# Prefetch of the residual input tiles for the feed-forward phase: buffers, load semaphores and the first two loads move into the attention phase

A Trainium2 kernel in raw Bass, reviewed for correctness before it was run.

## The reference

~~~python
import numpy as np
import jax
import jax.numpy as jnp
def _softmax(x, axis=-1):
    return jax.nn.softmax(x, axis=axis)
def _gelu(x):
    return jax.nn.gelu(x, approximate=True)
def _silu(x):
    return jax.nn.silu(x)
def _sigmoid(x):
    return jax.nn.sigmoid(x)
def _layernorm(x, axis=-1, eps=1e-05):
    m = jnp.mean(x, axis=axis, keepdims=True)
    v = jnp.var(x, axis=axis, keepdims=True)
    return (x - m) / jnp.sqrt(v + eps)
def _scatter_add(tgt, idx, src, axis=0):
    return tgt.at[idx].add(src)
def _segment_sum(src, seg, n):
    return jax.ops.segment_sum(src, seg, n)
kernel_name = 'mk_pixart_resid_d1_seqx_r8_e0ad9f'
def setup_inputs(seed: int=0):
    np.random.seed(seed)
    _w = jnp.asarray
    def _rec_inputs():
        import jax
        import jax.numpy as jnp
        _rk = jax.random.key(seed)
        x = -0.0002928 + 1 * jax.random.normal(jax.random.fold_in(_rk, 1), (64, 64, 128), jnp.float32)
        _lenS = 64 - jax.random.randint(jax.random.fold_in(_rk, 7), (64,), 0, max(1, 64 // 4) + 1, jnp.int32)
        _lenS2 = 64 - jax.random.randint(jax.random.fold_in(_rk, 8), (64,), 0, max(1, 64 // 4) + 1, jnp.int32)
        cond_1024 = 0.000887014 + 1.03683 * jax.random.normal(jax.random.fold_in(_rk, 11), (64, 128), jnp.float32)
        _ctx_1024P = jax.random.normal(jax.random.fold_in(_rk, 12), (64, 16, 128), jnp.float32)
        _ctx_1024c = jax.random.dirichlet(jax.random.fold_in(_rk, 512), 0.3 * jnp.ones((16,), jnp.float32), (64, 64))
        _ctx_1024t = jnp.einsum('bsk,bkd->bsd', _ctx_1024c, _ctx_1024P)
        _ctx_1024t = _ctx_1024t * jax.lax.rsqrt(jnp.mean(jnp.square(_ctx_1024t)) + 1e-12) * 0.953939
        ctx_1024 = -0.000761806 + 0.999296 * (_ctx_1024t + 0.3 * jax.random.normal(jax.random.fold_in(_rk, 612), (64, 64, 128), jnp.float32))
        return (x, cond_1024, ctx_1024)
    x, cond_1024, ctx_1024 = _rec_inputs()
    def _L0_xcond_setup():
        import jax, jax.numpy as jnp
        import numpy as np
        import math
        B, S, CTX, D, H, DH = (2, 256, 32, 128, 16, 64)
        INNER = H * DH
        DFF = 4 * D
        def layernorm(x, eps=1e-05):
            m = jnp.mean(x, axis=-1, keepdims=True)
            v = jnp.var(x, axis=-1, keepdims=True)
            return (x - m) * jax.lax.rsqrt(v + eps)
        def adaln(x, t, w, b):
            emb = t @ w + b
            scale, shift = jnp.split(emb, 2, axis=-1)
            return layernorm(x) * (1.0 + scale) + shift
        def mha(xq, ctx, wq, wk, wv, wo, bo):
            b, sq, _ = xq.shape
            sk = ctx.shape[1]
            q = (xq @ wq).reshape(b, sq, H, DH).transpose(0, 2, 1, 3)
            k = (ctx @ wk).reshape(b, sk, H, DH).transpose(0, 2, 1, 3)
            v = (ctx @ wv).reshape(b, sk, H, DH).transpose(0, 2, 1, 3)
            scores = jnp.einsum('bhqd,bhkd->bhqk', q, k) / math.sqrt(DH)
            attn = jax.nn.softmax(scores, axis=-1)
            out = jnp.einsum('bhqk,bhkd->bhqd', attn, v)
            out = out.transpose(0, 2, 1, 3).reshape(b, sq, INNER)
            return out @ wo + bo
        def glu_ff(x, w1, b1, w2, b2):
            u = x @ w1 + b1
            a, gate = jnp.split(u, 2, axis=-1)
            return a * jax.nn.gelu(gate, approximate=False) @ w2 + b2
        key = jax.random.key(seed)
        ks = jax.random.split(key, 24)
        s = 1.0 / math.sqrt(D)
        def n(k, shape, scale=1.0):
            return jax.random.normal(k, shape, dtype=jnp.float32) * scale
        return {'x': n(ks[0], (B, S, D)), 't': n(ks[1], (B, 1, D)), 'context': n(ks[2], (B, CTX, D)), 'attn1_wq': n(ks[3], (D, INNER), s), 'attn1_wk': n(ks[4], (D, INNER), s), 'attn1_wv': n(ks[5], (D, INNER), s), 'attn1_wo': n(ks[6], (INNER, D), s), 'attn1_bo': n(ks[7], (D,), 0.01), 'attn2_wq': n(ks[8], (D, INNER), s), 'attn2_wk': n(ks[9], (D, INNER), s), 'attn2_wv': n(ks[10], (D, INNER), s), 'attn2_wo': n(ks[11], (INNER, D), s), 'attn2_bo': n(ks[12], (D,), 0.01), 'ff_w1': n(ks[13], (D, 2 * DFF), s), 'ff_b1': n(ks[14], (2 * DFF,), 0.01), 'ff_w2': n(ks[15], (DFF, D), 1.0 / math.sqrt(DFF)), 'ff_b2': n(ks[16], (D,), 0.01), 'norm1_w': n(ks[17], (D, 2 * D), s), 'norm1_b': n(ks[18], (2 * D,), 0.01), 'norm2_w': n(ks[19], (D, 2 * D), s), 'norm2_b': n(ks[20], (2 * D,), 0.01), 'norm3_w': n(ks[21], (D, 2 * D), s), 'norm3_b': n(ks[22], (2 * D,), 0.01)}
    _L0_xcond_all = _L0_xcond_setup()
    _L0_xcond_in = {k: v for k, v in _L0_xcond_all.items() if k in ('attn1_wq', 'attn1_wk', 'attn1_wv', 'attn1_wo', 'attn1_bo', 'attn2_wq', 'attn2_wk', 'attn2_wv', 'attn2_wo', 'attn2_bo', 'ff_w1', 'ff_b1', 'ff_w2', 'ff_b2', 'norm1_w', 'norm1_b', 'norm2_w', 'norm2_b', 'norm3_w', 'norm3_b')}
    del _L0_xcond_all
    def _L0_ffn_setup():
        import jax, jax.numpy as jnp
        import numpy as np
        HIDDEN = 128
        NUM_EXPERTS = 8
        TOP_K = 2
        key = jax.random.key(seed)
        k_x, k_r, k_w1, k_w2 = jax.random.split(key, 4)
        x = jax.random.normal(k_x, (4, 256, HIDDEN), dtype=jnp.float32)
        router_w = jax.random.normal(k_r, (NUM_EXPERTS, HIDDEN), dtype=jnp.float32) * HIDDEN ** (-0.5)
        w1 = jax.random.normal(k_w1, (NUM_EXPERTS, HIDDEN, 2 * HIDDEN), dtype=jnp.float32) * HIDDEN ** (-0.5)
        w2 = jax.random.normal(k_w2, (NUM_EXPERTS, 2 * HIDDEN, HIDDEN), dtype=jnp.float32) * (2 * HIDDEN) ** (-0.5)
        return {'x': x, 'router_w': router_w, 'w1': w1, 'w2': w2}
    _L0_ffn_all = _L0_ffn_setup()
    _L0_ffn_in = {k: v for k, v in _L0_ffn_all.items() if k in ('router_w', 'w1', 'w2')}
    del _L0_ffn_all
    return {'x': x, 'cond_1024': cond_1024, 'ctx_1024': ctx_1024, 'L0_xcond_attn1_wq': _L0_xcond_in['attn1_wq'], 'L0_xcond_attn1_wk': _L0_xcond_in['attn1_wk'], 'L0_xcond_attn1_wv': _L0_xcond_in['attn1_wv'], 'L0_xcond_attn1_wo': _L0_xcond_in['attn1_wo'], 'L0_xcond_attn1_bo': _L0_xcond_in['attn1_bo'], 'L0_xcond_attn2_wq': _L0_xcond_in['attn2_wq'], 'L0_xcond_attn2_wk': _L0_xcond_in['attn2_wk'], 'L0_xcond_attn2_wv': _L0_xcond_in['attn2_wv'], 'L0_xcond_attn2_wo': _L0_xcond_in['attn2_wo'], 'L0_xcond_attn2_bo': _L0_xcond_in['attn2_bo'], 'L0_xcond_ff_w1': _L0_xcond_in['ff_w1'], 'L0_xcond_ff_b1': _L0_xcond_in['ff_b1'], 'L0_xcond_ff_w2': _L0_xcond_in['ff_w2'], 'L0_xcond_ff_b2': _L0_xcond_in['ff_b2'], 'L0_xcond_norm1_w': _L0_xcond_in['norm1_w'], 'L0_xcond_norm1_b': _L0_xcond_in['norm1_b'], 'L0_xcond_norm2_w': _L0_xcond_in['norm2_w'], 'L0_xcond_norm2_b': _L0_xcond_in['norm2_b'], 'L0_xcond_norm3_w': _L0_xcond_in['norm3_w'], 'L0_xcond_norm3_b': _L0_xcond_in['norm3_b'], 'L0_ffn_router_w': _L0_ffn_in['router_w'], 'L0_ffn_w1': _L0_ffn_in['w1'], 'L0_ffn_w2': _L0_ffn_in['w2']}
def reference(x, cond_1024, ctx_1024, L0_xcond_attn1_wq, L0_xcond_attn1_wk, L0_xcond_attn1_wv, L0_xcond_attn1_wo, L0_xcond_attn1_bo, L0_xcond_attn2_wq, L0_xcond_attn2_wk, L0_xcond_attn2_wv, L0_xcond_attn2_wo, L0_xcond_attn2_bo, L0_xcond_ff_w1, L0_xcond_ff_b1, L0_xcond_ff_w2, L0_xcond_ff_b2, L0_xcond_norm1_w, L0_xcond_norm1_b, L0_xcond_norm2_w, L0_xcond_norm2_b, L0_xcond_norm3_w, L0_xcond_norm3_b, L0_ffn_router_w, L0_ffn_w1, L0_ffn_w2):
    import jax
    import jax.numpy as jnp
    def _L0_xcond_ref(x, t, context, attn1_wq, attn1_wk, attn1_wv, attn1_wo, attn1_bo, attn2_wq, attn2_wk, attn2_wv, attn2_wo, attn2_bo, ff_w1, ff_b1, ff_w2, ff_b2, norm1_w, norm1_b, norm2_w, norm2_b, norm3_w, norm3_b):
        import jax, jax.numpy as jnp
        import numpy as np
        import math
        B, S, CTX, D, H, DH = (2, 256, 32, 128, 16, 64)
        INNER = H * DH
        DFF = 4 * D
        def layernorm(x, eps=1e-05):
            m = jnp.mean(x, axis=-1, keepdims=True)
            v = jnp.var(x, axis=-1, keepdims=True)
            return (x - m) * jax.lax.rsqrt(v + eps)
        def adaln(x, t, w, b):
            emb = t @ w + b
            scale, shift = jnp.split(emb, 2, axis=-1)
            return layernorm(x) * (1.0 + scale) + shift
        def mha(xq, ctx, wq, wk, wv, wo, bo):
            b, sq, _ = xq.shape
            sk = ctx.shape[1]
            q = (xq @ wq).reshape(b, sq, H, DH).transpose(0, 2, 1, 3)
            k = (ctx @ wk).reshape(b, sk, H, DH).transpose(0, 2, 1, 3)
            v = (ctx @ wv).reshape(b, sk, H, DH).transpose(0, 2, 1, 3)
            scores = jnp.einsum('bhqd,bhkd->bhqk', q, k) / math.sqrt(DH)
            attn = jax.nn.softmax(scores, axis=-1)
            out = jnp.einsum('bhqk,bhkd->bhqd', attn, v)
            out = out.transpose(0, 2, 1, 3).reshape(b, sq, INNER)
            return out @ wo + bo
        def glu_ff(x, w1, b1, w2, b2):
            u = x @ w1 + b1
            a, gate = jnp.split(u, 2, axis=-1)
            return a * jax.nn.gelu(gate, approximate=False) @ w2 + b2
        h1 = adaln(x, t, norm1_w, norm1_b)
        x = mha(h1, h1, attn1_wq, attn1_wk, attn1_wv, attn1_wo, attn1_bo) + x
        h2 = adaln(x, t, norm2_w, norm2_b)
        x = mha(h2, context, attn2_wq, attn2_wk, attn2_wv, attn2_wo, attn2_bo) + x
        h3 = adaln(x, t, norm3_w, norm3_b)
        x = glu_ff(h3, ff_w1, ff_b1, ff_w2, ff_b2) + x
        return x
    def _L0_ffn_ref(x, router_w, w1, w2):
        import jax, jax.numpy as jnp
        import numpy as np
        HIDDEN = 128
        NUM_EXPERTS = 8
        TOP_K = 2
        bsz, seq, hidden = x.shape
        tokens = x.reshape(-1, hidden)
        logits = tokens @ router_w.T
        topk_vals, topk_idx = jax.lax.top_k(logits, TOP_K)
        weights = jax.nn.softmax(topk_vals, axis=-1)
        h = jnp.einsum('td,edf->etf', tokens, w1)
        h = jax.nn.gelu(h, approximate=False)
        out_all = jnp.einsum('etf,efd->etd', h, w2)
        out_ted = jnp.transpose(out_all, (1, 0, 2))
        gathered = jnp.take_along_axis(out_ted, topk_idx[:, :, None], axis=1)
        output = jnp.sum(weights[:, :, None] * gathered, axis=1)
        return output.reshape(bsz, seq, hidden)
    x = x + _L0_xcond_ref(_layernorm(x, axis=-1), cond_1024[:, None, :], ctx_1024, L0_xcond_attn1_wq, L0_xcond_attn1_wk, L0_xcond_attn1_wv, L0_xcond_attn1_wo, L0_xcond_attn1_bo, L0_xcond_attn2_wq, L0_xcond_attn2_wk, L0_xcond_attn2_wv, L0_xcond_attn2_wo, L0_xcond_attn2_bo, L0_xcond_ff_w1, L0_xcond_ff_b1, L0_xcond_ff_w2, L0_xcond_ff_b2, L0_xcond_norm1_w, L0_xcond_norm1_b, L0_xcond_norm2_w, L0_xcond_norm2_b, L0_xcond_norm3_w, L0_xcond_norm3_b)
    x = x + _L0_ffn_ref(_layernorm(x, axis=-1), L0_ffn_router_w, L0_ffn_w1, L0_ffn_w2)
    return x
_drawn_inputs = setup_inputs
def setup_inputs(seed=0):
    import zlib
    import numpy as np
    out = dict(_drawn_inputs(seed))
    spreads = {}
    factors = {'L0_xcond_attn1_bo': 8.0,
     'L0_xcond_attn2_bo': 23.744,
     'L0_xcond_ff_b1': 8.0,
     'L0_xcond_ff_b2': 25.795,
     'L0_xcond_norm1_b': 4.252,
     'L0_xcond_norm2_b': 8.0,
     'L0_xcond_norm3_b': 8.0}
    for name, (base, spread) in spreads.items():
        noise = np.random.default_rng([zlib.crc32(name.encode()), seed]).standard_normal(out[name].shape)
        drawn = base * np.exp(spread * noise) if base else spread * noise
        out[name] = jnp.asarray(drawn.astype(out[name].dtype))
    for name, factor in factors.items():
        out[name] = (out[name] * factor).astype(out[name].dtype)
    return out
~~~

## The kernel before

This version passed the check below.

Parts that the change does not touch are left out, as marked.

~~~python
from contextlib import ExitStack
import concourse.bass as bass
from concourse import mybir
F32 = mybir.dt.float32
F32R = mybir.dt.float32r
U32 = mybir.dt.uint32
ALU = mybir.AluOpType
ACT = mybir.ActivationFunctionType
AX_X = mybir.AxisListType.X
P = 128
BANK = 512
RING = 4
EPS = 1e-5
def landed(k, u):
    return (k - u) * 8 + 16
class Intake:
    def __init__(self, nc, ctx, name, sizes, mem, norm, bias, before, context=None, swaps=True):
        def sem(n):
            return ctx.enter_context(nc.semaphore(f"{name}_{n}"))
        self.nc, self.mem, self.norm, self.bias, self.before, self.context = nc, mem, norm, bias, before, context
        self.swaps = swaps
        self.S, self.D, self.GT, self.NB, self.NG = sizes["S"], sizes["D"], 4 * sizes["S"], 4, sizes["NG"]
# ... lines 23 to 36 left out
        self.s_swap = sem("swap")
    def load_context(self, sp, k, u):
        sp.dma_start(self.mem["c_in"][u][:],
                     self.context[bass.ds(k * 2, 2)].rearrange("t p d -> p t d")).then_inc(self.s_ctx[u], 16)
    def statistics(self, dve, k):
        nc, y, stats, mv = self.nc, self.mem["y"], self.mem["stats"], self.mem["mv"]
        for t in range(2):
            ins = nc.vector.bn_stats(stats[:, t, :], y[:, bass.ds(k * 2 + t, 1), :])
        if isinstance(k, int) and k == 0:
            ins.then_inc(self.s_stats0, 1)
# ... lines 47 to 60 left out
    def normalised(self, dve, k, u):
        nc, y, mv = self.nc, self.mem["y"], self.mem["mv"]
        dve.wait_ge(self.s_rstd, k + 1)
        for t in range(2):
            ins = nc.vector.tensor_scalar(self.z[u][:, t:t + 1, :], y[:, bass.ds(k * 2 + t, 1), :], mv[:, t, 0:1],
                                          self.mem["rstd"][:, t:t + 1], ALU.subtract, ALU.mult)
        ins.then_inc(self.s_z, 1)
        dve.wait_ge(self.s_z, k + 1)
        yk = y[:, bass.ds(k * 2, 2), :]
        nc.vector.tensor_tensor(yk, yk, self.bias.unsqueeze(1).to_broadcast([P, 2, self.D]), ALU.add).then_inc(self.s_yb, 1)
    def transpose_tokens(self, pe, k, u):
        nc, tps, ident, GT = self.nc, self.mem["tps"], self.mem["ident"], self.GT
        pe.wait_ge(self.s_z, k + 1)
        if self.context is not None:
            pe.wait_ge(self.s_ctx[u], landed(k, u))
        if not (isinstance(k, int) and k == 0):
            pe.wait_ge(self.s_hf, k)
# ... lines 78 to 85 left out
    def modulate(self, dve, k, u):
        nc, tps, S, NB, hT, sT = self.nc, self.mem["tps"], self.S, self.NB, self.hT[u], self.sT[u]
        s_hi, s_lo = self.mem["s_hi"][u], self.mem["s_lo"][u]
        dve.wait_ge(self.s_tps, k + 1)
        if self.context is not None:
            nc.vector.tensor_copy(sT[:], tps[:, self.GT:2 * self.GT])
        for b in range(NB):
            ins = nc.vector.tensor_scalar(hT[:, S * b:S * b + S], tps[:, S * b:S * b + S],
                                          self.mem["scale"][:, self.norm, bass.ds(k * NB + b, 1)],
                                          self.mem["shift"][:, self.norm, bass.ds(k * NB + b, 1)], ALU.mult, ALU.add)
        ins.then_inc(self.s_hf, 1)
        dve.wait_ge(self.s_hf, k + 1)
        nc.vector.tensor_copy(s_hi[:], sT[:]).then_inc(self.s_hi, 1)
        dve.wait_ge(self.s_hi, k + 1)
        nc.vector.tensor_tensor(s_lo[:], sT[:], s_hi[:].bitcast(F32), ALU.subtract).then_inc(self.s_h, 1)
    def swap(self, pool, k, u):
        nc, w_hi, w_lo = self.nc, self.mem["w_hi"][u], self.mem["w_lo"][u]
        pool.wait_ge(self.s_h, k + 1)
        whole, high = (a.rearrange("d (p b k) -> d p b k", p=2, b=2)
                       for a in (self.sT[u][:], self.mem["s_hi"][u][:].bitcast(F32)))
        for b in range(2):
            nc.gpsimd.tensor_tensor(w_lo[:, :, b, :], whole[:, :, 1 - b, :], high[:, :, 1 - b, :], ALU.subtract)
        for b in range(2):
            ins = nc.gpsimd.tensor_copy(w_hi[:, :, b, :], high[:, :, 1 - b, :])
        ins.then_inc(self.s_swap, 1)
class FeedForward:
    PIECE = 512
    def __init__(self, nc, ctx, sizes, mem, inputs, intake):
        def sb(n, shape, dt=F32):
            return ctx.enter_context(nc.sbuf_tensor(n, shape, dt))
        def sem(n):
            return ctx.enter_context(nc.semaphore(f"ff_{n}"))
        D, E, F, DFF, NG = sizes["D"], sizes["E"], sizes["F"], sizes["DFF"], sizes["NG"]
        self.nc, self.mem, self.inputs, self.intake = nc, mem, inputs, intake
        self.D, self.E, self.GT, self.FB = D, E, 4 * sizes["S"], DFF // P
        A_hi, A_lo, B_hi, _ = (a[:] for a in mem["attn"][0])
        w1_parts = B_hi.rearrange("d two h e -> d two (h e)")
        self.w1_hi, self.w1_lo = w1_parts[:, 0, :], w1_parts[:, 1, :]
        self.e1_hi, self.e1_lo = (a.rearrange("d h e -> d (h e)") for a in (A_hi, A_lo))
        self.w1, self.e1 = sb("w1", [D, 2 * DFF])[:], sb("e1", [D, E * F])[:]
        self.w2, self.e2 = sb("w2", [P, self.FB, D]), sb("e2", [P, E, F // P, D])
        self.b1 = mem["rowsT"][:, E:]
        self.gate = sb("gate", [P, 2, self.GT])
        self.hid = sb("hid", [P, self.FB, self.GT])
        self.banks = [mem["two_banks"][:, BANK * i:BANK * i + BANK] for i in range(2)]
        self.split_steps = (0, NG - 3, NG - 2, NG - 1)
        self.pieces = [(w, hi, lo, slice(o, o + self.PIECE))
                       for w, hi, lo in ((self.w1, self.w1_hi, self.w1_lo), (self.e1, self.e1_hi, self.e1_lo))
                       for o in range(0, w.shape[1], self.PIECE)]
        self.s_load = sem("weights_loaded")
        self.s_split = sem("weights_split")
        self.s_u = sem("u")
        self.s_gate = sem("gate")
        self.s_hid = sem("hid")
        self.s_ff = sem("ff")
        self.s_xy = sem("xy")
    def load_weights(self, sp):
        e1 = self.e1.rearrange("d (e f) -> d e f", e=self.E)
        sp.dma_start(self.w1, self.inputs["ff_w1"]).then_inc(self.s_load, 16)
        sp.dma_start(e1, self.inputs["e_w1"].rearrange("e d f -> d e f")).then_inc(self.s_load, 16)
        sp.dma_start(self.w2[:], self.inputs["ff_w2"].rearrange("(c p) d -> p c d", p=P)).then_inc(self.s_load, 16)
        sp.dma_start(self.e2[:], self.inputs["e_w2"].rearrange("e (c p) d -> p e c d", p=P)).then_inc(self.s_load, 16)
    def split_weights(self, pool, step):
        if step not in self.split_steps:
            return
        pool.wait_ge(self.s_load, 16 * 4)
        each = -(-len(self.pieces) // len(self.split_steps))
        at = self.split_steps.index(step) * each
        for i, (w, hi, lo, cols) in enumerate(self.pieces[at:at + each]):
            self.nc.gpsimd.tensor_copy(hi[:, cols], w[:, cols]).then_inc(self.s_split, 1)
            pool.wait_ge(self.s_split, 2 * (at + i) + 1)
            self.nc.gpsimd.tensor_tensor(lo[:, cols], w[:, cols], hi[:, cols].bitcast(F32), ALU.subtract).then_inc(self.s_split, 1)
    def hidden(self, pe, k, u, c):
        FB, GT, h_hi, h_lo = self.FB, self.GT, self.mem["s_hi"][u], self.mem["s_lo"][u]
        first = isinstance(k, int) and k == 0
        if c == 0:
            pe.wait_ge(self.intake.s_h, k + 1)
        if c == 0 and first:
            pe.wait_ge(self.s_split, 2 * len(self.pieces))
        elif c == 0:
            pe.wait_ge(self.s_xy, k)
        elif not (first and c == 1):
            pe.wait_ge(self.s_hid, k * FB + (c - 1))
        for i, w in enumerate((FB + c, c)):
            o, cols = self.banks[c % 2][:, GT * i:GT * i + GT], slice(P * w, P * w + P)
            self.nc.tensor.matmul(o, self.w1_hi[:, cols], h_hi[:], start=True, stop=False)
            self.nc.tensor.matmul(o, self.w1_hi[:, cols], h_lo[:], start=False, stop=False)
            ins = self.nc.tensor.matmul(o, self.w1_lo[:, cols], h_hi[:], start=False, stop=True)
        ins.then_inc(self.s_u, 1)
    def gates(self, act, k, c):
        FB = self.FB
        act.wait_ge(self.s_u, k * FB + (c + 1))
        if not (isinstance(k, int) and k == 0 and c < 2):
            act.wait_ge(self.s_hid, k * FB + (c - 1))
        self.nc.scalar.activation(self.gate[:, c % 2, :], self.banks[c % 2][:, 0:self.GT], ACT.Gelu,
                                  bias=self.b1[:, FB + c:FB + c + 1]).then_inc(self.s_gate, 1)
    def gated(self, dve, k, c):
        dve.wait_ge(self.s_gate, k * self.FB + (c + 1))
        self.nc.vector.scalar_tensor_tensor(out=self.hid[:, c, :], in0=self.banks[c % 2][:, self.GT:2 * self.GT],
                                            scalar=self.b1[:, c:c + 1], in1=self.gate[:, c % 2, :],
                                            op0=ALU.add, op1=ALU.mult).then_inc(self.s_hid, 1)
    def output(self, pe, k):
        pe.wait_ge(self.s_hid, k * self.FB + self.FB)
        D = self.D
        for t in range(2):
            for c in range(self.FB):
                ins = self.nc.tensor.matmul(self.banks[0][:, D * t:D * t + D], self.hid[:, c, P * t:P * t + P],
                                            self.w2[:, c, :], start=c == 0, stop=c == self.FB - 1)
        ins.then_inc(self.s_ff, 1)
def attention_phase(nc, sizes, mem, intakes, weights, ff):
    S, D, H, NG = sizes["S"], sizes["D"], sizes["H"], sizes["NG"]
    GT, NB, NP = 4 * S, 4, 2
    HC = BANK // S
    QC = BANK // D
    ATTENTIONS = len(weights)
    y, ident, hT, s_hi_buf, s_lo_buf = mem["y"], mem["ident"], mem["hT"], mem["s_hi"], mem["s_lo"]
    G_JOBS, T_JOBS, V_JOBS = H * GT // BANK, H // 2 // QC, 2 * (H // 2) // QC
    JOBS = G_JOBS + 2 * T_JOBS + 2 * V_JOBS
    with ExitStack() as ctx:
        def sb(n, shape, dt=F32):
            return ctx.enter_context(nc.sbuf_tensor(f"attn_{n}", shape, dt))
        def ps(n, shape):
            return ctx.enter_context(nc.psum_tensor(f"attn_{n}", shape, F32))
        def sem(n):
            return ctx.enter_context(nc.semaphore(f"attn_{n}"))
        G = sb("G", [D, H // 2, 4, NP, S])
        V = [sb(f"V{u}", [P, NB, H // 2, D]) for u in range(2)]
        Pr = [[sb(f"P{u}{p}", [P, H, S]) for p in range(NP)] for u in range(2)]
        PT = sb("PT", [P, NP, H // 2, P])
        top = sb("top", [P, H])
        total = sb("total", [P, H])
        inv = [sb(f"inv{p}", [P, H]) for p in range(NP)]
        ring = [ps(f"ring{i}", [P, BANK]) for i in range(RING)]
        Sps = mem["two_banks"]
        ops = ps("ops", [P, BANK])
        s_full = sem("ring_full")
        s_free = sem("ring_free")
        s_S = sem("scores")
        s_top = sem("top")
        s_sub = sem("sub")
        s_exp = sem("exp")
        s_sum = sem("sum")
        s_inv = sem("inv")
        s_P = sem("P")
        s_o = sem("o")
        s_y = sem("y")
        block = ctx.enter_context(nc.Block())
        def turn(n, local):
            return local if isinstance(n, int) and n == 0 else n * JOBS + (local - 2 * T_JOBS)
        def locals_of(n):
            if isinstance(n, int) and n == 0:
                return [G_JOBS, G_JOBS + V_JOBS], None
            if isinstance(n, int) and n == ATTENTIONS * NG:
                return None, [0, T_JOBS]
            t0 = G_JOBS
            return [t0 + T_JOBS, t0 + 2 * T_JOBS + V_JOBS], [t0, t0 + T_JOBS + V_JOBS]
        def steps(eng, body):
            for a in range(ATTENTIONS):
                body(a, 0, 0)
                with eng.Fori(0, NG - 5, 2) as i:
                    body(a, i + 1, 1)
                    body(a, i + 2, 0)
                for g in range(NG - 3, NG):
                    body(a, g, g % 2)
            body(ATTENTIONS - 1, NG, 0)
        ff_blocks = (range(0, 1), range(1, ff.FB))
        def intake_of(a, g):
            return (intakes[a + 1], g - NG) if isinstance(g, int) and g >= NG else (intakes[a], g)
        @block.sync
        def _(sp):
            intake = intakes[1]
            intake.load_context(sp, 0, 0)
            intake.load_context(sp, 1, 1)
            ff.load_weights(sp)
            def later(k, u):
                sp.wait_ge(intake.s_tps, k - 1)
                intake.load_context(sp, k, u)
            with sp.Fori(0, NG - 3, 2) as i:
                later(i + 2, 0)
                later(i + 3, 1)
        @block.gpsimd
        def _(pool):
            def normalise(n, u, p):
                pool.wait_ge(s_inv, n * 2 + (p + 1))
                pr = Pr[u][p]
                nc.gpsimd.tensor_tensor(pr[:], pr[:], inv[p][:].unsqueeze(2).to_broadcast([P, H, S]),
                                        ALU.mult).then_inc(s_P, 1)
            def body(a, g, u):
                n = g + a * NG
                static = isinstance(g, int)
                if static and g == NG:
                    return
                intake, k = intake_of(a, g + 2)
                intake.rstd(pool, k)
                normalise(n, u, 0)
                intake, k = intake_of(a, g + 1)
                if intake.swaps:
                    intake.swap(pool, k, 1 - u)
                normalise(n, u, 1)
                if static and a == 1:
                    ff.split_weights(pool, g)
            steps(pool, body)
        @block.scalar
        def _(act):
            def copy_out(step, local, out):
                act.wait_ge(s_full, turn(step, local) + 1)
                nc.scalar.copy(out, ring[local % RING][:]).then_inc(s_free, 1)
            def exps(n, u, p):
                act.wait_ge(s_sub, n * 2 + (p + 1))
                nc.scalar.activation(Pr[u][p][:], Pr[u][p][:], ACT.Exp).then_inc(s_exp, 1)
            def body(a, g, u):
                n = g + a * NG
                last = isinstance(g, int) and g == NG
                values, transposed = locals_of(n)
                if not last:
                    for j in range(G_JOBS):
                        copy_out(n, j, G[:, j, :, :, :])
                for p in range(NP):
                    if transposed:
                        for c in range(T_JOBS):
                            copy_out(n, transposed[p] + c, PT[:, p, QC * c:QC * c + QC, :])
                    if last:
                        for c in ff_blocks[p]:
                            ff.gates(act, 0, c)
                    if not last:
                        for i in range(V_JOBS):
# ... lines 312 to 322 left out
        def _(dve):
# ... lines 324 to 335 left out
            def residual(a, g, p):
                dve.wait_ge(s_o, g * 2 + (2 * NG * a + p + 1))
                if p == 0:
                    dve.wait_ge(intakes[a].s_yb, g + 1)
                yt = y[:, bass.ds(g * 2 + p, 1), :]
                nc.vector.tensor_tensor(yt, ops[:, 0:D].unsqueeze(1), yt, ALU.add).then_inc(s_y, 1)
            def body(a, g, u):
# ... lines 343 to 354 left out
                if not now:
                    ff.gated(dve, 0, 0)
                if not first:
                    residual(*before, 0)
# ... lines 359 to 367 left out
                else:
                    for c in ff_blocks[1][:-1]:
                        ff.gated(dve, 0, c)
                if not first:
                    residual(*before, 1)
                if not now:
                    ff.gated(dve, 0, ff.FB - 1)
            steps(dve, body)
        @block.tensor
        def _(pe):
# ... lines 378 to 440 left out
            def body(a, g, u):
# ... lines 442 to 449 left out
                if not now:
                    pe.wait_ge(s_sub, 2 * ATTENTIONS * NG)
                    ff.hidden(pe, 0, 0, 0)
                if now:
                    scores(n, u, 0)
# ... lines 455 to 465 left out
                else:
                    for c in ff_blocks[1][:-1]:
                        ff.hidden(pe, 0, 0, c)
                if tl:
                    weighted_sum(n, 1 - u, 1, tl[1])
                if not now:
                    ff.hidden(pe, 0, 0, ff.FB - 1)
                    ff.output(pe, 0)
            steps(pe, body)
def setup_phase(nc, sizes, mem, inputs, following):
    S, D, H, NG, BATCH = sizes["S"], sizes["D"], sizes["H"], sizes["NG"], sizes["BATCH"]
    HP = H // 2
    NT = 2 * NG
    XC = 4
    dh = S
    y, scale, shift, ident = mem["y"], mem["scale"], mem["shift"], mem["ident"]
    with ExitStack() as ctx:
        def sb(n, shape, dt=F32):
            return ctx.enter_context(nc.sbuf_tensor(f"set_{n}", shape, dt))
        def sem(n):
            return ctx.enter_context(nc.semaphore(f"set_{n}"))
        x = sb("x", [P, NT, D])
        E = sizes["E"]
        NROW = BATCH + 6 + E + 2 * sizes["DFF"] // P
        rows = sb("rows", [NROW, D])
        rowsT = sb("rowsT", [D, BATCH + 6])
        nw = sb("nw", [D, 3, 2 * D])
        biases = sb("biases", [1, 3, D])
# ... lines 494 to 501 left out
        ring = [ctx.enter_context(nc.psum_tensor(f"set_ring{i}", [P, BANK], F32)) for i in range(5)]
        misc = [mem["two_banks"][:, BANK * i:BANK * i + BANK] for i in range(2)]
        NR = len(ring)
        s_x = [sem(f"x{i}") for i in range(XC)]
        s_cond0 = sem("cond_loaded")
        s_cond = sem("small_loaded")
# ... lines 508 to 510 left out
        s_half = sem("half")
        s_rowsT = sem("rowsT")
        s_cT = sem("cT")
        s_emb = sem("emb")
# ... lines 515 to 525 left out
        TB = HP * P // BANK
        AB = H * D // BANK
        PB = BANK // P
        TURNS = 3 * TB + 2 * AB
        FACTOR = (dh ** -0.5, 1.0)
# ... lines 531 to 539 left out
        @block.sync
        def _(sp):
            for a in range(2):
                for m, n in enumerate(("wq", "wk", "wv")):
                    sp.dma_start(w_in[a][m][:], inputs[f"attn{a + 1}_{n}"]).then_inc(s_w[a][m], 16)
                sp.dma_start(wo[a][:], inputs[f"attn{a + 1}_wo"].rearrange("(h p) d -> p h d", p=P)).then_inc(s_w[a][3], 16)
        @block.gpsimd
        def _(pool):
# ... lines 548 to 577 left out
        def _(act):
            act.dma_start(rows[0:BATCH, :], inputs["cond"]).then_inc(s_cond0, 16)
            for i in range(XC):
                act.dma_start(x[:, i * per:i * per + per, :],
                              inputs["x"][i * per:i * per + per].rearrange("t p d -> p t d")).then_inc(s_x[i], 16)
            for a in range(2):
                n = a * TURNS
# ... lines 585 to 596 left out
        def _(dve):
            def statistics(i):
                piece = slice(i * per, i * per + per)
                dve.wait_ge(s_x[i], 16)
                for t in range(i * per, i * per + per):
                    nc.vector.bn_stats(stats[:, t, :], x[:, t, :]).then_inc(s_stats, 1)
# ... lines 603 to 627 left out
            dve.wait_ge(s_rowsT, 1)
            nc.vector.tensor_copy(mem["rowsT"][:], misc[0][:, BATCH + 6:NROW])
            nc.vector.tensor_copy(rowsT[:], misc[0][:, 0:BATCH + 6]).then_inc(s_cT, 1)
            dve.wait_ge(s_y, per)
            following.statistics(dve, 0)
# ... lines 633 to 635 left out
            for i in range(3):
                nb = rowsT[:, BATCH + 2 * i:BATCH + 2 * i + 2]
                src = misc[1][:, 2 * BATCH * i:2 * BATCH * i + 2 * BATCH]
                nc.vector.tensor_scalar(scale[:, i, :], src[:, 0:BATCH], nb[:, 0:1], 1.0, ALU.add, ALU.add)
# ... lines 640 to 650 left out
        def _(pe):
# ... lines 652 to 658 left out
            for a in range(2):
# ... lines 660 to 669 left out
                if a == 1:
                    pe.wait_ge(s_cT, 1)
                    for i in range(3):
                        for c in range(2):
                            o = BATCH * (2 * i + c)
                            ins = nc.tensor.matmul(misc[1][:, o:o + BATCH], nw[:, i, D * c:D * c + D], rowsT[:, 0:BATCH],
                                                   start=True, stop=True)
                    ins.then_inc(s_emb, 1)
                    pe.wait_ge(s_ones, 1)
                    nc.tensor.matmul(misc[0][:, 0:3 * D], ones[:], biases[:].rearrange("a b d -> a (b d)"),
                                     start=True, stop=True).then_inc(s_bias, 1)
                pe.wait_ge(s_free, n)
                pe.wait_ge(s_w[a][3], 16)
                for product, (left, right) in enumerate(((wT[1], wT[0]), (wT[2], wo[a]))):
                    for i in range(AB):
                        par, c = i // (AB // 2), i % (AB // 2)
                        half = slice(dh * par, dh * par + dh)
                        bank = turned(n)
                        for j in range(PB):
                            k = PB * c + j
                            ins = nc.tensor.matmul(bank[:, D * j:D * j + D], left[half, k, :], right[half, k, :],
                                                   start=True, stop=True)
                        ins.then_inc(s_full, 1)
                        n += 1
                    if a == 1 and product == 0:
                        following.transpose_tokens(pe, 0, 0)
                if a == 0:
                    pe.wait_ge(s_cond0, 16)
                    pe.wait_ge(s_cond, 16 * 11)
                    nc.tensor.transpose(misc[0][:, 0:NROW], rows[:], ident[0:NROW, 0:NROW]).then_inc(s_rowsT, 1)
def feed_forward_phase(nc, sizes, mem, intake, ff, inputs, out):
    S, D, NG = sizes["S"], sizes["D"], sizes["NG"]
    E, F = sizes["E"], sizes["F"]
    DFF = sizes["DFF"]
    GT, NB = 4 * S, 4
    FB, EB = DFF // P, F // P
    y, ident = mem["y"], mem["ident"]
    with ExitStack() as ctx:
        def sb(n, shape, dt=F32):
            return ctx.enter_context(nc.sbuf_tensor(f"ff_{n}", shape, dt))
        def ps(n, shape):
            return ctx.enter_context(nc.psum_tensor(f"ff_{n}", shape, F32))
        def sem(n):
            return ctx.enter_context(nc.semaphore(f"ff_{n}"))
        e1_hi, e1_lo = (a.rearrange("d (e f) -> d e f", e=E) for a in (ff.e1_hi, ff.e1_lo))
        e2, routerT = ff.e2, mem["rowsT"][:, 0:E]
        iota = sb("iota", [P, E])
        euler = sb("euler", [P, 2])
        x = [sb(f"x{u}", [P, 2, D]) for u in range(2)]
        odd = sb("odd", [P, 2, D])
        xn = sb("xn", [P, 2, D])
        xT = [sb(f"xT{u}", [D, GT]) for u in range(2)]
        x_hi = [sb(f"x_hi{u}", [D, GT], F32R) for u in range(2)]
        x_lo = [sb(f"x_lo{u}", [D, GT], F32R) for u in range(2)]
        eh = [sb(f"eh{i}", [P, EB, GT]) for i in range(E)]
        xstats = sb("xstats", [P, 2, 6])
        xmv = sb("xmv", [P, 2, 2])
        xvar = sb("xvar", [P, 2])
        xrstd = sb("xrstd", [P, 2])
        logits = sb("logits", [P, 2, E])
        best = sb("best", [P, 2, 8])
        place = sb("place", [P, 2, 8], U32)
        placef = sb("placef", [P, 2, 2])
        diff = sb("diff", [P, 2])
        ratio = sb("ratio", [P, 2])
        denom = sb("denom", [P, 2])
        p1 = sb("p1", [P, 2])
        p2 = sb("p2", [P, 2])
        second = sb("second", [P, 2, E])
        mix = [sb(f"mix{u}", [P, 2, E]) for u in range(2)]
        xps = ps("xps", [P, BANK])
        hps = [ps(f"hps{i}", [P, BANK]) for i in range(2)]
        ops = [ps(f"ops{i}", [P, BANK]) for i in range(2)]
        OB = BANK // D
        HALVES = E // OB
        ADDS = 2 * E + 2
        s_x = [sem(f"x_loaded{u}") for u in range(2)]
        s_const = sem("const")
        s_xy0 = sem("xy0")
        s_ff, s_xy = ff.s_ff, ff.s_xy
        s_xs = sem("xs")
        s_xa = sem("xa")
        s_xv = sem("xv")
        s_xr = sem("xr")
        s_xn = sem("xn")
        s_xps = sem("xps")
        s_xhi = sem("xhi")
        s_xT = sem("xT")
        s_lg = sem("lg")
        s_lgs = sem("lgs")
        s_best = sem("best")
        s_place = sem("place")
        s_ratio = sem("ratio")
        s_soft = sem("soft")
        s_mix = sem("mix")
        s_eh = sem("eh_psum")
        s_eg = sem("eh")
        s_eo = sem("eo")
        s_acc = sem("acc")
        s_out = [sem(f"out{u}") for u in range(2)]
        block = ctx.enter_context(nc.Block())
        def job_start(job):
            return job * OB + max(job - (2 * HALVES - 2), 0)
        def steps(eng, body):
            body(-1, 1)
            body(0, 0)
            with eng.Fori(0, NG - 5, 2) as i:
                body(i + 1, 1)
                body(i + 2, 0)
            for g in range(NG - 3, NG):
                body(g, g % 2)
        @block.sync
        def _(sp):
            def load(k, u):
                sp.dma_start(x[u][:], inputs["x"][bass.ds(k * 2, 2)].rearrange("t p d -> p t d")).then_inc(s_x[u], 16)
            load(0, 0)
            load(1, 1)
            def body(g, u):
                if isinstance(g, int) and g < 0:
                    return
                sp.wait_ge(s_acc, g * ADDS + ADDS)
                sp.dma_start(out[bass.ds(g * 2, 2)].rearrange("t p d -> p t d"), x[u][:]).then_inc(s_out[u], 16)
                if not (isinstance(g, int) and g >= NG - 2):
                    sp.wait_ge(s_out[u], landed(g, u))
                    load(g + 2, u)
            steps(sp, body)
            for u in range(2):
                sp.wait_ge(s_out[u], landed(NG - 2 + u, u))
        @block.gpsimd
        def _(pool):
            nc.gpsimd.iota(iota[:], [[1, E]], base=0, channel_multiplier=0,
                           allow_small_or_imprecise_dtypes=True).then_inc(s_const, 1)
            nc.gpsimd.memset(euler[:], 2.718281828459045).then_inc(s_const, 1)
            pool.wait_ge(s_const, 2)
            def body(g, u):
                if not (isinstance(g, int) and (g < 0 or g >= NG - 2)):
                    intake.rstd(pool, g + 2)
                if not (isinstance(g, int) and g >= NG - 1):
                    pool.wait_ge(s_xv, g + 2)
                    nc.gpsimd.tensor_tensor(xrstd[:], xvar[:], mem["neg_half"][:, 0:2], ALU.pow).then_inc(s_xr, 1)
                    pool.wait_ge(s_place, g + 2)
                    nc.gpsimd.tensor_tensor(ratio[:], euler[:], diff[:], ALU.pow).then_inc(s_ratio, 1)
            steps(pool, body)
        @block.scalar
        def _(act):
            def expert(g, e):
                act.wait_ge(s_eh, g * E + (e + 1))
                nc.scalar.activation(eh[e][:], hps[e % 2][:], ACT.Gelu).then_inc(s_eg, 1)
            def body(g, u):
                static = isinstance(g, int)
                ahead = not (static and g >= NG - 1)
                now = not (static and g < 0)
                for e in range(E):
                    if ahead and now and 2 <= e < 2 + FB:
                        ff.gates(act, g + 1, e - 2)
                    if now:
                        expert(g, e)
                if ahead:
                    act.wait_ge(s_xps, g + 2)
                    nc.scalar.copy(xT[1 - u][:], xps[:, 0:GT])
                    nc.scalar.copy(x_hi[1 - u][:], xps[:, 0:GT]).then_inc(s_xhi, 1)
            steps(act, body)
        @block.vector
        def _(dve):
            dve.wait_ge(s_const, 2)
            def sum_xy(k, u):
                dve.wait_ge(s_x[u], landed(k, u))
                dve.wait_ge(intake.s_yb, k + 1)
                nc.vector.tensor_tensor(x[u][:], x[u][:], y[:, bass.ds(k * 2, 2), :], ALU.add).then_inc(s_xy0, 1)
            def after_feed_forward(k, u):
                dve.wait_ge(s_ff, k + 1)
                dve.wait_ge(s_xy0, k + 1)
                nc.vector.tensor_tensor(x[u][:], ff.banks[0][:, 0:2 * D].rearrange("p (t d) -> p t d", d=D), x[u][:],
                                        ALU.add).then_inc(s_xy, 1)
                dve.wait_ge(s_xy, k + 1)
                for t in range(2):
                    ins = nc.vector.bn_stats(xstats[:, t, :], x[u][:, t, :])
                ins.then_inc(s_xs, 1)
                dve.wait_ge(s_xs, 1)
                dve.wait_ge(s_xs, k + 1)
                for t in range(2):
                    ins = nc.vector.bn_aggr(xmv[:, t, :], xstats[:, t, :])
                ins.then_inc(s_xa, 1)
                dve.wait_ge(s_xa, k + 1)
                nc.vector.tensor_scalar(xvar[:], xmv[:, :, 1], EPS, None, ALU.add).then_inc(s_xv, 1)
            def normalised_x(k, u):
                dve.wait_ge(s_xr, k + 1)
                for t in range(2):
                    ins = nc.vector.tensor_scalar(xn[:, t, :], x[u][:, t, :], xmv[:, t, 0:1], xrstd[:, t:t + 1],
                                                  ALU.subtract, ALU.mult)
                ins.then_inc(s_xn, 1)
            def transposed_x(k, u):
                dve.wait_ge(s_xhi, k + 1)
                nc.vector.tensor_tensor(x_lo[u][:], xps[:, 0:GT], x_hi[u][:].bitcast(F32), ALU.subtract).then_inc(s_xT, 1)
            def route(k, u):
                dve.wait_ge(s_lg, k + 1)
                nc.vector.tensor_copy(logits[:], xps[:, GT:GT + 2 * E].rearrange("p (t e) -> p t e", e=E)).then_inc(s_lgs, 1)
                dve.wait_ge(s_lgs, 1)
                dve.wait_ge(s_lgs, k + 1)
                for t in range(2):
                    ins = nc.vector.max(best[:, t, :], logits[:, t, :])
                ins.then_inc(s_best, 1)
                dve.wait_ge(s_best, 1)
                dve.wait_ge(s_best, k + 1)
                for t in range(2):
                    nc.vector.max_index(place[:, t, :], best[:, t, :], logits[:, t, :])
                nc.vector.tensor_tensor(diff[:], best[:, :, 1], best[:, :, 0], ALU.subtract).then_inc(s_place, 1)
            def mixture(k, u):
                dve.wait_ge(s_place, k + 1)
                nc.vector.tensor_copy(placef[:], place[:, :, 0:2])
                dve.wait_ge(s_ratio, k + 1)
# ... lines 881 to 917 left out
            def body(g, u):
# ... lines 919 to 922 left out
                if ahead and now:
                    ff.gated(dve, g + 1, 0)
                if stats_ahead:
                    intake.statistics(dve, g + 2)
                if ahead and now:
                    for c in range(1, FB):
                        ff.gated(dve, g + 1, c)
                if now:
                    mixture(g, u)
# ... lines 932 to 955 left out
        def _(pe):
# ... lines 957 to 961 left out
            def router_logits(k, u):
                pe.wait_ge(s_xT, k + 1)
                for t in range(2):
                    ins = nc.tensor.matmul(xps[:, GT + E * t:GT + E * t + E], xT[u][:, P * t:P * t + P], routerT,
                                           start=True, stop=True)
                ins.then_inc(s_lg, 1)
# ... lines 968 to 976 left out
            def expert_out(g, job):
# ... lines 978 to 982 left out
                for i in range(OB):
# ... lines 984 to 986 left out
                    for c in range(EB):
                        ins = nc.tensor.matmul(ops[t][:, D * i:D * i + D], eh[e][:, c, P * t:P * t + P], e2[:, e, c, :],
                                               start=c == 0, stop=c == EB - 1)
                ins.then_inc(s_eo, 1)
            def body(g, u):
# ... lines 992 to 994 left out
                for e in range(E - 1):
                    if ahead and now and 2 <= e < 2 + FB:
                        ff.hidden(pe, g + 1, 1 - u, e - 2)
                    if now:
                        expert_hidden(g, u, e)
                if ahead and now:
                    ff.output(pe, g + 1)
                if now:
                    expert_hidden(g, u, E - 1)
# ... lines 1004 to 1016 left out
def build(nc, inputs, out):
    BATCH, S, D = inputs["x"].shape
    INNER = inputs["attn1_wq"].shape[1]
    E, _, F = inputs["e_w1"].shape
    T = BATCH * S
# ... lines 1022 to 1027 left out
    H, NT, GT = sizes["H"], T // P, 4 * S
    with ExitStack() as ctx:
        def sb(n, shape, dt=F32):
            return ctx.enter_context(nc.sbuf_tensor(n, shape, dt))
        mem = dict(
            y=sb("y", [P, NT, D]),
            scale=sb("scale", [D, 3, BATCH]),
            shift=sb("shift", [D, 3, BATCH]),
            rowsT=sb("rowsT", [D, sizes["E"] + 2 * sizes["DFF"] // P]),
            bias=sb("bias", [P, 3 * D]),
            ident=sb("ident", [P, P]),
# ... lines 1039 to 1051 left out
            two_banks=ctx.enter_context(nc.psum_tensor("two_banks", [P, 2 * BANK], F32)),
            tps=ctx.enter_context(nc.psum_tensor("tps", [P, BANK], F32)),
# ... lines 1054 to 1057 left out
        def products(stack, a):
            return [stack.enter_context(nc.sbuf_tensor(f"{n}{a}", shape, F32R))
# ... lines 1060 to 1062 left out
        setup_phase(nc, sizes, mem, inputs, intake1)
        ff = FeedForward(nc, ctx, sizes, mem, inputs, intake3)
        attention_phase(nc, sizes, mem, [intake1, intake2, intake3], mem["attn"], ff)
        feed_forward_phase(nc, sizes, mem, intake3, ff, inputs, out)
_INS = ["x", "cond_1024", "ctx_1024"] + [f"L0_xcond_{n}" for n in (
    "attn1_wq", "attn1_wk", "attn1_wv", "attn1_wo", "attn1_bo", "attn2_wq", "attn2_wk", "attn2_wv", "attn2_wo",
    "attn2_bo", "ff_w1", "ff_b1", "ff_w2", "ff_b2", "norm1_w", "norm1_b", "norm2_w", "norm2_b", "norm3_w",
    "norm3_b")] + ["L0_ffn_router_w", "L0_ffn_w1", "L0_ffn_w2"]
_NAMES = {"cond_1024": "cond", "ctx_1024": "context", "L0_ffn_router_w": "router_w", "L0_ffn_w1": "e_w1",
          "L0_ffn_w2": "e_w2"}
def kernel(**inputs):
# ... lines 1074 to 1079 left out
    for name in _INS:
# ... lines 1081 to 1083 left out
        aps[short] = nc.dram_tensor(f"in_{name}", a.shape, _mybir.dt.from_np(a.dtype), kind="ExternalInput").ap()
    out = nc.dram_tensor("out", inputs["x"].shape, F32, kind="ExternalOutput").ap()
# ... lines 1086 to 1089 left out
~~~

## The change

The feed-forward phase started by loading its first two groups of `x` from DRAM, so its first sum had to wait for a fresh DMA. The change gives the two `x` tiles and their load semaphores to the long-lived `FeedForward` object. The first two loads then go out on the sync queue during the attention phase, behind the weight loads. Later loads keep their old place and order, through the shared method `load_x`.

~~~diff
--- before.py
+++ after.py
@@ -126,14 +126,16 @@
         self.w2, self.e2 = sb("w2", [P, self.FB, D]), sb("e2", [P, E, F // P, D])
         self.b1 = mem["rowsT"][:, E:]
         self.gate = sb("gate", [P, 2, self.GT])
         self.hid = sb("hid", [P, self.FB, self.GT])
+        self.x = [sb(f"x{u}", [P, 2, D]) for u in range(2)]
         self.banks = [mem["two_banks"][:, BANK * i:BANK * i + BANK] for i in range(2)]
         self.split_steps = (0, NG - 3, NG - 2, NG - 1)
         self.pieces = [(w, hi, lo, slice(o, o + self.PIECE))
                        for w, hi, lo in ((self.w1, self.w1_hi, self.w1_lo), (self.e1, self.e1_hi, self.e1_lo))
                        for o in range(0, w.shape[1], self.PIECE)]
         self.s_load = sem("weights_loaded")
+        self.s_x = [sem(f"x_loaded{u}") for u in range(2)]
         self.s_split = sem("weights_split")
         self.s_u = sem("u")
         self.s_gate = sem("gate")
         self.s_hid = sem("hid")
@@ -144,8 +146,10 @@
         sp.dma_start(self.w1, self.inputs["ff_w1"]).then_inc(self.s_load, 16)
         sp.dma_start(e1, self.inputs["e_w1"].rearrange("e d f -> d e f")).then_inc(self.s_load, 16)
         sp.dma_start(self.w2[:], self.inputs["ff_w2"].rearrange("(c p) d -> p c d", p=P)).then_inc(self.s_load, 16)
         sp.dma_start(self.e2[:], self.inputs["e_w2"].rearrange("e (c p) d -> p e c d", p=P)).then_inc(self.s_load, 16)
+    def load_x(self, sp, k, u):
+        sp.dma_start(self.x[u][:], self.inputs["x"][bass.ds(k * 2, 2)].rearrange("t p d -> p t d")).then_inc(self.s_x[u], 16)
     def split_weights(self, pool, step):
         if step not in self.split_steps:
             return
         pool.wait_ge(self.s_load, 16 * 4)
@@ -256,8 +260,10 @@
             intake = intakes[1]
             intake.load_context(sp, 0, 0)
             intake.load_context(sp, 1, 1)
             ff.load_weights(sp)
+            ff.load_x(sp, 0, 0)
+            ff.load_x(sp, 1, 1)
             def later(k, u):
                 sp.wait_ge(intake.s_tps, k - 1)
                 intake.load_context(sp, k, u)
             with sp.Fori(0, NG - 3, 2) as i:
@@ -711,12 +717,11 @@
             return ctx.enter_context(nc.psum_tensor(f"ff_{n}", shape, F32))
         def sem(n):
             return ctx.enter_context(nc.semaphore(f"ff_{n}"))
         e1_hi, e1_lo = (a.rearrange("d (e f) -> d e f", e=E) for a in (ff.e1_hi, ff.e1_lo))
-        e2, routerT = ff.e2, mem["rowsT"][:, 0:E]
+        e2, routerT, x = ff.e2, mem["rowsT"][:, 0:E], ff.x
         iota = sb("iota", [P, E])
         euler = sb("euler", [P, 2])
-        x = [sb(f"x{u}", [P, 2, D]) for u in range(2)]
         odd = sb("odd", [P, 2, D])
         xn = sb("xn", [P, 2, D])
         xT = [sb(f"xT{u}", [D, GT]) for u in range(2)]
         x_hi = [sb(f"x_hi{u}", [D, GT], F32R) for u in range(2)]
@@ -742,9 +747,8 @@
         ops = [ps(f"ops{i}", [P, BANK]) for i in range(2)]
         OB = BANK // D
         HALVES = E // OB
         ADDS = 2 * E + 2
-        s_x = [sem(f"x_loaded{u}") for u in range(2)]
         s_const = sem("const")
         s_xy0 = sem("xy0")
         s_ff, s_xy = ff.s_ff, ff.s_xy
         s_xs = sem("xs")
@@ -779,20 +783,16 @@
             for g in range(NG - 3, NG):
                 body(g, g % 2)
         @block.sync
         def _(sp):
-            def load(k, u):
-                sp.dma_start(x[u][:], inputs["x"][bass.ds(k * 2, 2)].rearrange("t p d -> p t d")).then_inc(s_x[u], 16)
-            load(0, 0)
-            load(1, 1)
             def body(g, u):
                 if isinstance(g, int) and g < 0:
                     return
                 sp.wait_ge(s_acc, g * ADDS + ADDS)
                 sp.dma_start(out[bass.ds(g * 2, 2)].rearrange("t p d -> p t d"), x[u][:]).then_inc(s_out[u], 16)
                 if not (isinstance(g, int) and g >= NG - 2):
                     sp.wait_ge(s_out[u], landed(g, u))
-                    load(g + 2, u)
+                    ff.load_x(sp, g + 2, u)
             steps(sp, body)
             for u in range(2):
                 sp.wait_ge(s_out[u], landed(NG - 2 + u, u))
         @block.gpsimd
@@ -832,9 +832,9 @@
         @block.vector
         def _(dve):
             dve.wait_ge(s_const, 2)
             def sum_xy(k, u):
-                dve.wait_ge(s_x[u], landed(k, u))
+                dve.wait_ge(ff.s_x[u], landed(k, u))
                 dve.wait_ge(intake.s_yb, k + 1)
                 nc.vector.tensor_tensor(x[u][:], x[u][:], y[:, bass.ds(k * 2, 2), :], ALU.add).then_inc(s_xy0, 1)
             def after_feed_forward(k, u):
                 dve.wait_ge(s_ff, k + 1)
~~~

## The check

The check is the build for the chip, then a run in the instruction-level simulator with its race detector on. The run must end, and the outputs must be finite and agree with the reference within bounds. The ways it can end:

A. it passes
B. a data race: two accesses to the same memory (SBUF, PSUM or DRAM) that nothing orders, a PSUM bank conflict among them
C. a semaphore race: a wait that different increments can meet, or an increment or clear that is not ordered with a wait and can change what the wait sees
D. deadlock or hang: instructions wait on each other for ever, whether the build finds the cycle, the simulator stops, or the run times out
E. NaN or inf turns up in an output or on the way
F. wrong values: finite, but they differ from the reference by more than the check allows
G. a read of memory that was never written or still holds another tile's data, or an access out of bounds
H. the build refuses the kernel: no space, an operand or instruction that the hardware rules do not allow, or a check of the builder such as low-precision accumulation
I. the chip stops the program with an error

## The review, before the run

Sizes used: S=64, D=128, H=16, E=8, F=256, DFF=512, T=4096, NG=16, GT=256.

**SBUF space.** This is the largest risk, since `self.x` adds 2 × 1 KiB per partition during attention, the fullest phase.
- Long-lived: `y` is 16384 B. `scale`, `shift`, `rowsT`, `bias` and `ident` are 3648 B.
- The paired 1 KiB buffers (z, c_in, hT, context transpose, s_hi, s_lo, w_hi, w_lo) come to about 16384 B. Their declarations are left out, so this is inferred from use.
- The products of two attentions take 4 × 8 KiB each, so 65536 B.
- FeedForward: w1 4096, e1 8192, w2 2048, e2 8192, gate 2048, hid 4096, in all 28672 B.
- Attention: G 16384, V 32768, Pr 16384, PT 8192, small 256, in all 73984 B.

That is about 204.6 kB before and 206.7 kB after. The Trainium skill's "SBUF — State Buffer" page puts the usable part at about 208 KiB, or 212992 B. About 6 kB stays free. In the feed-forward phase the total is unchanged, and in setup `FeedForward` does not exist yet.

**Memory reused under the early DMA.** `x[u]` lies where setup tensors lay. The loads are issued in the attention block, after the setup block has ended. `load_weights` already writes reused setup memory at the same point. The old code also wrote reused attention memory at the start of the feed-forward block. The block boundary therefore already carries this kind of order. No attention tensor shares the new tiles, because `ctx` holds them to the end of the kernel.

**Load to first read.** `sum_xy` waits `dve.wait_ge(ff.s_x[u], landed(k, u))`. For k=0 and k=1 this is 16, which one full DMA supplies. No wait in the attention block is needed, because nothing there touches `x`. Carrying a semaphore across blocks is already done with `s_ff` and the intake semaphores.

**Counts.** Each `s_x[u]` gets one load in attention and seven in the feed-forward body (g = 0..13 loads 2..15). That makes 8 × 16 = 128. The last wait is landed(14,0) = landed(15,1) = 128. The old `load(0, 0)` and `load(1, 1)` are removed, so nothing is counted twice.

**Reuse of x[u].** The store waits for `s_acc` at `g * ADDS + ADDS`. The next load waits `sp.wait_ge(s_out[u], landed(g, u))`. Both are unchanged, so at most one load per semaphore is in flight and no wait can be met by a different load's increments.

**Sync queue order.** The two loads have no waits and come before the Fori of `later`, so they cannot block it. Fori(0, 13, 2) still loads contexts 2..15. No cycle is added.

**Names and scope.** The semaphores become `ff_x_loaded0/1`, and the phase's own pair of that name is gone. The SBUF names change from `ff_x0/1` to `x0/1`. Setup uses the `set_` prefix, attention `attn_`, and DRAM `in_`, so no visible name collides. `x` is rebound from `ff.x` before its closures use it. The semaphore total in the feed-forward phase is unchanged, and attention holds two more, far below 256.

**Access patterns.** `load_x` has the same slice, rearrange and destination shape [P, 2, D] as the old `load`. `build` passes the same `inputs` object to `FeedForward` and to the phase. A static k=0 or 1 and a loop-expression k both occurred before.

**Uninitialised reads and numerics.** Every `x` tile is loaded in full before its first read. `x` is an input that nothing writes, so loading it earlier gives the same values. PSUM use, matmul flags and arithmetic are untouched.

The place that deserves the least trust is the SBUF budget, because some long-lived declarations are not shown. The next is a load semaphore that is still pending across a block boundary.

A 92%, B 2%, C 1%, D 1%, E 0.3%, F 0.7%, G 0.5%, H 2%, I 0.5%

Forecast: A.

## The result

The version passed the check.

## Why

The change alters when and from where two loads are issued. The data path and the arithmetic stay the same. The pass agrees with the following reasons.

**Lifetime of the tiles.** `self.x = [sb(f"x{u}", [P, 2, D]) for u in range(2)]` is made on the `ctx` handed in by `build`, after `setup_phase` has returned. The tiles therefore stay allocated through attention and feed-forward, and no `attn_` or phase-local tensor can take their bytes. Had they been made on the attention phase's own `ExitStack`, their space would have been free for phase tensors before `sum_xy` read it. That variant was not run.

**Earlier owners of those bytes.** If setup tensors held that space before, the order is the same one `ff.load_weights(sp)` already relied on. Those loads go into `ctx` tensors from the attention block's sync queue with no wait, and the version before the change passed with them. `load_x` comes directly after them on the same queue. How the block boundary makes this order is not visible in the code printed.

**First read.** `dve.wait_ge(ff.s_x[u], landed(k, u))` asks for 0·8+16 = 16 at k=0 and (1−1)·8+16 = 16 at k=1. One load supplies exactly 16. Apart from the two loads themselves, nothing in the visible attention code touches these tiles.

**Counts over the loops.** The feed-forward body runs g = −1 and 0, then six loop trips for g = 1..12, then 13, 14 and 15. Loads are issued for g = 0..13, which brings in groups 2..15, seven per parity. With the early load that is eight, or 128 per semaphore. `landed(14, 0)` and `landed(15, 1)` are both 128.

Keeping the old `load(0, 0)` alongside the new one would have broken this. `s_x[0]` would reach 32 before group 2 was loaded, and `landed(2, 0)` is 32, so that wait could pass on stale data. Not run.

**One semaphore pair.** The phase's own `s_x` is deleted and both sides use `ff.s_x`. If the reader had kept a separate pair while the loads raised `ff.s_x`, the reader would wait for ever. Not run.

**Reuse of a tile.** `sp.wait_ge(s_out[u], landed(g, u))` still comes before `ff.load_x(sp, g + 2, u)`. The store has finished reading `x[u]` before the next load overwrites it. The store in turn waits for `s_acc`.

**Sync queue.** The two early loads carry no wait and precede the `Fori` that calls `later`. They cannot hold back the context loads in a cycle.

**Space.** The two tiles add 2048 bytes per partition during attention. The build accepted this.

The evidence does not settle the exact space left, because some long-lived declarations are left out. It does not show whether the two loads have landed by the end of the attention block or only later; the wait covers both. It does not show whether the first sum really starts sooner, because no timing is printed.

## On a chip

The Trainium skill's "DMA: Bandwidth & Descriptors" page says that only the full count of 16 means a transfer has landed, and that two transfers in flight on one semaphore can fill each other's count. By the code each `s_x[u]` has one load in flight at a time, so that hazard is closed. Nothing shown is a chip run, so the real order across the block boundary and any time gained stay open.

## The review in hindsight

The forecast was right. A central step was the count: "Each `s_x[u]` gets one load in attention and seven in the feed-forward body (g = 0..13 loads 2..15). That makes 8 × 16 = 128", together with the note that the old `load(0, 0)` and `load(1, 1)` are gone. The space sum, partly inferred from use, predicted that the tiles fit, and the build accepted them; the exact total is not shown.

One argument was thinner than it reads. "Carrying a semaphore across blocks is already done with `s_ff` and the intake semaphores" rests on precedents raised by compute engines. A DMA semaphore that may still be pending when a block ends has no visible precedent in the older kernel: `s_load` and `s_ctx` are both raised and waited for in the attention block. The review did list this as its second doubt. What answers it is the `sum_xy` wait for the full 16, which covers a load that lands before or after the block ends. That the block's end leaves the count alone is not visible in the code printed; the pass agrees with it.

## What to carry to other kernels

When a load is moved into an earlier phase, check at least these things: the tile and its semaphore outlive both phases, whatever held the tile's bytes before has finished with them, nothing writes the source between the new place and the old one, the old load is gone, the reader waits on the semaphore the load raises, and the total count still equals the last wait. Add the tile's bytes to the fullest phase it now lives through. Where a wait is meant for one transfer of a series, make sure that its semaphore has one transfer in flight, since the Trainium skill's DMA page says only the full count means the data has landed.
